# A change to a kernel

A Trainium2 kernel in raw Bass. Each change is traced through the code before it is run; then its result is given, and at the end why.

## The inputs

The reference program's inputs, by name, type and shape:

~~~text
x: float32 [32, 128, 1024]
ctx_4096: float32 [32, 128, 1024]
L0_xattn_Wq: float32 [64, 128]
L0_xattn_bq: float32 [64]
L0_xattn_Wk: float32 [64, 128]
L0_xattn_bk: float32 [64]
L0_xattn_Wv: float32 [128, 128]
L0_xattn_bv: float32 [128]
L0_ffn_weight: float32 [1024, 1024]
L0_ffn_bias: float32 [1024]
L0_ffn_gate_w: float32 [8, 1024]
L0_ffn_in_channel_scale: float32 [8, 1024]
L0_ffn_out_channel_scale: float32 [8, 1024]
L1_xattn_Wq: float32 [1024, 1024]
L1_xattn_bq: float32 [1024]
L1_xattn_Wk: float32 [1024, 1024]
L1_xattn_bk: float32 [1024]
L1_ffn_A: float32 [8, 16, 1024]
L1_ffn_B: float32 [8, 1024, 16]
L1_ffn_Wr: float32 [8, 1024]
L1_ffn_br: float32 [8]
~~~

## The kernel

This version passes the check below. Parts that the changes do not touch are left out, as marked.

~~~python
from contextlib import ExitStack
import concourse.bass as bass
from concourse import mybir
F32 = mybir.dt.float32
F32R = mybir.dt.float32r
ALU = mybir.AluOpType
ACT = mybir.ActivationFunctionType
AX_X = mybir.AxisListType.X
P = 128
HALF = 512
EPS = 1e-5
class Steps:
    def __init__(self, sem, per):
        self.sem, self.per = sem, per
# ... lines 15 to 22 left out
def build(nc, x, ctx_, wq0, bq0, wk0, bk0, wv0, bv0, w_ffn, b_ffn, gate, ics, ocs,
          wq1, bq1, wk1, bk1, a1, b1, wr1, br1, out):
    NB, S, D = x.shape
    DQK = wq0.shape[0]
# ... lines 27 to 29 left out
    T = D // P
    SCALE1 = float(D) ** -0.5
    LORA = 2.0 * E
    TS = T // 2
    assert S == P and HR == P and 2 * DQK == P and D == 2 * HALF
    top = ExitStack()
    with top:
        def sb(name, shape, dt=F32, stack=top):
            return stack.enter_context(nc.sbuf_tensor(name, shape, dt))
        def sem(name, stack=top):
            return stack.enter_context(nc.semaphore(name))
# ... lines 41 to 43 left out
        wqkT = sb("wqkT", [P, P])
# ... lines 45 to 58 left out
        with ExitStack() as before:
            ics_f = sb("ics_f", [96, D], F32, before)
            ocs_f = sb("ocs_f", [96, D], F32, before)
        ics3 = sb("ics3", [96, D], F32R)
        ocs3 = sb("ocs3", [96, D], F32R)
# ... lines 64 to 77 stand in the diff
        lowT = sb("lowT", [P, T, HR + E])
# ... lines 79 to 81 left out
        with ExitStack() as shared_memory:
            c_in = sb("c_in", [P, D], F32, shared_memory)
            xn = sb("xn", [P, D], F32, shared_memory)
        y_hi = sb("y_hi", [P, T, P], F32R)
        y_lo = sb("y_lo", [P, T, P], F32R)
        c_loaded = sem("c_loaded")
        xn_loaded = sem("xn_loaded")
        with ExitStack() as tmp:
# ... lines 90 to 98 left out
            STAGES = 4
            m_stage = sb("m_stage", [P, STAGES, HALF], F32R, tmp)
            bias_cols = sb("bias_cols", [P, 2 * T], F32, tmp)
            scale_hi = bias_rows[64:96, :]
            bank = [tmp.enter_context(nc.psum_tensor(f"setup{i}", [P, HALF], F32)) for i in range(8)]
# ... lines 104 to 124 left out
            m_hi_made = sem("m_hi_made", tmp)
# ... lines 126 to 130 left out
            m_stored = [sem(f"m_stored{i}", tmp) for i in range(STAGES)]
            f_order = list(range(TS, T)) + list(range(TS))
# ... lines 133 to 141 left out
            def columns(i):
                return slice((i % 2) * HALF, (i % 2 + 1) * HALF)
            def key_columns(ft):
                return slice((ft % TS) * P, (ft % TS + 1) * P)
            with nc.Block() as block:
                @block.sync
                def _(sp):
# ... lines 149 to 153 left out
                    for i in range(2):
                        sp.dma_start(wk_nat_late[:, i * TS:(i + 1) * TS, :],
                                     wk1[i * HALF:(i + 1) * HALF, 0:HALF].rearrange("(t p) f -> p t f", p=P)).then_inc(wk_late_in[i], 16)
# ... lines 157 to 168 left out
                    sp.dma_start(c_in[:, :], ctx_[0]).then_inc(c_loaded, 16)
                    sp.dma_start(xn[:, :], x[0]).then_inc(xn_loaded, 16)
                    for dst, src in ((bqk_col[0:DQK, :], bq0.unsqueeze(1)), (bqk_col[DQK:P, :], bk0.unsqueeze(1)),
                                     (bv_col[:, :], bv0.unsqueeze(1)), (br_rows[:, :], br1.partition_broadcast(P))):
# ... lines 173 to 181 stand in the diff
                        if (kind, i) == ("b", 1):
                            sp.wait_ge(scales_split, 6)
                            sp.dma_start(bias_rows[:, :], b_ffn.partition_broadcast(P)).then_inc(bias_rows_in, 16)
                        if (kind, i) == ("sign", T - 1):
# ... lines 186 to 192 stand in the diff
                def _(pool):
# ... lines 194 to 206 left out
                def _(act):
                    for t in range(T):
                        act.wait_ge(rows_in[t], 2 * 16)
                        nc.scalar.activation(wq_hi[:, t, :], wq_nat[:, t, :], ACT.Identity).then_inc(wq_hi_made, 1)
# ... lines 211 to 228 left out
                def _(dve):
# ... lines 230 to 272 left out
                    for n, (kind, i) in enumerate(groups):
# ... lines 274 to 288 left out
                        elif kind == "b":
                            turned = s[:, :].rearrange("q (t p) -> q t p", t=4)
                            hi, lo = (b[:, :].rearrange("q (p t) -> q t p", t=T)[:, 4 * i:4 * i + 4, :] for b in (bT_hi, bT_lo))
                            nc.vector.tensor_copy(hi, turned).then_inc(b_hi_made, 1)
                            dve.wait_ge(b_hi_made, i + 1)
                            last = nc.vector.tensor_tensor(lo, turned, hi.bitcast(F32), ALU.subtract)
                        elif kind == "bk_col":
                            nc.vector.tensor_copy(key_bias[:, :], s[:, 0:T])
                            last = nc.vector.tensor_copy(bqbk[:, :], s[:, T:T + 1])
# ... lines 298 to 304 stand in the diff
                            last = nc.vector.tensor_copy(query_bias[:, columns(i)], s[:, :])
                        last.then_inc(copied, 1)
                @block.tensor
                def _(pe):
                    mm = nc.tensor.matmul
# ... lines 310 to 402 left out
        q_hl = sb("q_hl", [P, D], F32R)
# ... lines 404 to 419 stand in the diff
        res = sb("res", [P, D])
        xnT = sb("xnT", [P, T, P])
        den_wide = xnT[:, 0:2, :].rearrange("p t c -> p (t c)")
# ... lines 423 to 450 left out
        def psum(name, shape):
            return top.enter_context(nc.psum_tensor(name, shape, F32))
        scores = [psum(f"scores{i}", [P, D]) for i in range(2)]
        acc = psum("acc", [P, D])
        shared = [psum(f"shared{i}", [P, HALF]) for i in range(2)]
# ... lines 456 to 461 left out
        normed = [sem(f"normed{i}") for i in range(4)]
        cT_done = sem("cT_done")
        qk_done = sem("qk_done")
# ... lines 465 to 467 left out
        kw_unit_done = sem("kw_unit_done")
        m_loaded = [sem(f"m_loaded{i}") for i in range(SLOTS)]
# ... lines 470 to 472 left out
        den_done = sem("den_done")
# ... lines 474 to 480 stand in the diff
        route_done = sem("route_done")
# ... lines 482 to 485 left out
        sc1_done = sem("sc1_done")
# ... lines 487 to 491 left out
        cT_hi_ready = sem("cT_hi_ready")
        cT_lo_ready = sem("cT_lo_ready")
# ... lines 494 to 500 left out
        kw_ready = sem("kw_ready")
# ... lines 502 to 505 left out
        p_summed = sem("p_summed")
# ... lines 507 to 513 stand in the diff
        biased = sem("biased")
# ... lines 515 to 540 left out
        TURN_NORM, TURN_EVICT, TURN_SOFT = 40, 4, 8
# ... lines 542 to 547 stand in the diff
            if isinstance(b, int):
# ... lines 549 to 566 stand in the diff
                        sp.dma_start(c_val[:, :], ctx_[c]).then_inc(val_loaded, 16)
# ... lines 568 to 587 stand in the diff
                        sp.dma_start(q_m[DQK:P, :].bitcast(F32), q_hl[0:DQK, :].bitcast(F32)).then_inc(doubled, 16)
                        sp.wait_ge(k_hi_ready, nth(2, b, 2))
                        sp.dma_start(k_hh[0:DQK, :].bitcast(F32), k_hh[DQK:P, :].bitcast(F32)).then_inc(doubled, 16)
# ... lines 591 to 597 stand in the diff
                iterations(sp, body)
                sp.wait_ge(stored, 16 * NB)
            @block.gpsimd
            def _(pool):
# ... lines 602 to 607 left out
                def norm_scale(i, b):
                    pool.wait_ge(var_ready[i], nth(1, b, 1))
                    pool.wait_ge(normed[i], nth(2, b - 1, 2) if i == 3 else nth(1, b - 1, 1))
                    pool_norm[i].begin(b)
# ... lines 612 to 618 stand in the diff
                        pool.wait_ge(out_ready, nth(2, c - 1, 2))
                        nc.gpsimd.tensor_tensor(res[:, :], x1[:, :], bias_rows[:, :], ALU.add).then_inc(biased, 1)
                    if chain:
                        norm_scale(2, c)
                    if prepare:
                        norm_scale(0, b)
                    if prepare and not attend:
                        constants()
                    if chain:
                        norm_scale(3, c)
                    if attend:
                        norm_scale(1, a)
                iterations(pool, body)
            @block.scalar
            def _(act):
                def normalize(i, b, to, src, columns=slice(0, D)):
                    act.wait_ge(shift_ready[i], nth(1, b, 1))
                    nc.scalar.activation(to[:, columns], src[:, columns], ACT.Identity, bias=shift[i][:, :],
                                         scale=rstd[i][:, :]).then_inc(normed[i], 1)
                def normalize_half(i, b, h, to, src):
                    act.wait_ge(shift_ready[i], nth(1, b, 1))
                    nc.scalar.activation(to[:, half(h)], src[:, half(h)], ACT.Identity, bias=shift[i][:, :],
                                         scale=rstd[i][:, :]).then_inc(normed[i], 1)
                def first_rows(c, banks):
                    act.wait_ge(xnT_done[1], nth(2, c, 1))
                    nc.scalar.activation(tile4(xnT, 0), banks[0], ACT.Identity).then_inc(xnT_a_ready[1], 1)
                    act.wait_ge(xnT_done[1], nth(2, c, 2))
                    nc.scalar.activation(tile4(xnT, 1), banks[1], ACT.Identity).then_inc(xnT_b_ready[1], 1)
                def evict_den(a, h):
                    act.wait_ge(den_turned, nth(2, a, h + 1))
                    act.wait_ge(x1_ready, nth(2, a - 1, 2))
                    nc.scalar.activation(den_rows[:, half(h)], scores[1][:, half(h)], ACT.Identity).then_inc(den_rows_ready, 1)
# ... lines 651 to 657 stand in the diff
                        normalize(1, c, xn_1, x1)
                        act.wait_ge(low_done, nth(1, c - 1, 1))
                        first_rows(c, (shared[0][:, :], shared[1][:, :]))
                    if chain:
                        act.wait_ge(gate_done, nth(1, c, 1))
                        nc.scalar.activation(gate_parts[:, :], shared[0][:, 0:P], ACT.Identity).then_inc(gate_parts_ready, 1)
                        act.wait_ge(r_max_ready, nth(1, c, 1))
                        nc.scalar.activation(r_exp[0][:, :], shared[0][:, P:P + E], ACT.Exp, bias=r_max[0][:, :],
                                             accum_out=r_sum[0][:, :]).then_inc(r_exp_ready, 1)
                        act.wait_ge(routeT_done, nth(1, c, 1))
# ... lines 668 to 676 stand in the diff
                            act.wait_ge(ffn_done, nth(2, c - 1, 2))
                            nc.scalar.activation(tile4(y_hi, h), tile4(xnT, h), ACT.Identity).then_inc(y_hi_ready, 1)
                    if chain:
                        for h in range(2):
                            act.wait_ge(oscale_done, nth(2, c, h + 1))
# ... lines 682 to 689 stand in the diff
                        if attend:
# ... lines 691 to 693 left out
                            nc.scalar.activation(prob[s % 2][:, :], scores[s % 2][:, :], ACT.Exp).then_inc(exp_ready, 1)
# ... lines 695 to 700 stand in the diff
                            nc.scalar.activation(p_hi[s % 2][:, :], prob[s % 2][:, :], ACT.Identity).then_inc(p_hi_ready, 1)
                        if chain and s == 3:
                            act.wait_ge(x2_ready, nth(2, c, 2))
                            normalize(2, c, xn_2, res, slice(0, D) if attend else half(0))
                        if chain and s == 6:
                            act_chain.begin(c)
                            act.wait_ge(s_max_ready, nth(1, c, 1))
                            act_chain.chain(act, nc.scalar.activation(r_bias[:, :], r_max[1][:, :], ACT.Identity, scale=SCALE1))
                            act_chain.end()
# ... lines 710 to 721 stand in the diff
                            nc.scalar.activation(q_hl[0:DQK, half(h)], scores[0][0:DQK, half(h)], ACT.Identity,
                                                 bias=bqk_col[0:DQK, :]).then_inc(q_hi_ready, 1)
                            nc.scalar.activation(k_hh[DQK:P, half(h)], scores[0][DQK:P, half(h)], ACT.Identity,
# ... lines 725 to 736 stand in the diff
# ... lines 737 to 744 left out
                    if chain:
                        act.wait_ge(sc1_done, nth(1, c, 1))
                        transposed_half(3, c)
                    if attend and not prepare:
                        act.wait_ge(xnT_done[3], nth(2, c, 2))
                        nc.scalar.activation(tile4(xnT, 1), shared[1][:, :], ACT.Identity).then_inc(xnT_b_ready[3], 1)
# ... lines 751 to 770 left out
            def _(dve):
# ... lines 772 to 809 left out
                def x1_half(a, h):
                    dve.wait_ge(den_rows_ready, nth(2, a, h + 1))
                    dve_attend.chain(dve, nc.vector.tensor_tensor(den_rows[:, half(h)], acc[:, half(h)], den_rows[:, half(h)], ALU.mult))
                    nc.vector.scalar_tensor_tensor(x1[:, half(h)], den_rows[:, half(h)], bv_col[:, :], x1[:, half(h)],
                                                   ALU.add, ALU.add).then_inc(x1_ready, 1)
                def y_remainder(c, h):
                    dve.wait_ge(y_hi_ready, nth(2, c, h + 1))
                    dve.wait_ge(ffn_done, nth(2, c - 1, 2))
                    nc.vector.tensor_tensor(tile4(y_lo, h), tile4(xnT, h), tile4(y_hi, h).bitcast(F32),
                                            ALU.subtract).then_inc(y_lo_ready, 1)
                def results(c, products):
                    dve.wait_ge(stored, nth(16, c - 1, 16))
                    dve.wait_ge(lora_scale_ready, nth(1, c, 1))
                    for h in range(2):
# ... lines 824 to 841 stand in the diff
# ... lines 842 to 896 left out
                    for s in range(T):
# ... lines 898 to 924 left out
                        if prepare and s == 3:
                            dve.wait_ge(xn_loaded, nth(16, b, 16))
                            dve_prepare.begin(b)
                            statistics(dve_prepare, 0, b, xn)
                            dve_prepare.end()
                        if chain and s == 4:
# ... lines 931 to 938 stand in the diff
                    if chain:
                        for h in (1, 0):
                            dve.wait_ge(att_done, nth(2, c, 2 - h))
                            nc.vector.scalar_tensor_tensor(res[:, half(h)], shared[h][:, :], r_inv[1][:, :], res[:, half(h)],
                                                           ALU.mult, ALU.add).then_inc(x3_ready, 1)
# ... lines 944 to 952 left out
                    if prepare:
                        for h in range(2):
# ... lines 955 to 957 left out
                            nc.vector.scalar_tensor_tensor(q_hl[DQK:P, half(h)], scores[0][0:DQK, half(h)], bqk_col[0:DQK, :],
                                                           q_hl[0:DQK, half(h)].bitcast(F32), ALU.add,
# ... lines 960 to 970 stand in the diff
# ... lines 971 to 1018 left out
            def _(pe):
                mm = nc.tensor.matmul
# ... lines 1021 to 1023 left out
                def transposes(h, src, semaphore, bank=None):
                    bank = shared[h][:, :] if bank is None else bank
                    for j in range(4):
                        t = 4 * h + j
                        last = nc.tensor.transpose(bank[:, j * P:(j + 1) * P], src[:, t * P:(t + 1) * P], ident[:, :])
                    last.then_inc(semaphore, 1)
# ... lines 1030 to 1034 left out
                def query_scores(a, t):
# ... lines 1036 to 1042 left out
                        pe.wait_ge(row_max, nth(8, a, t - 1))
# ... lines 1044 to 1061 stand in the diff
                def feed_forward(h, fs):
                    for f in fs:
                        mm(shared[h][:, :], y_hi[:, f, :], signT[:, f, half(h)], start=f == 0, stop=False)
                        last = mm(shared[h][:, :], y_lo[:, f, :], signT[:, f, half(h)], start=False, stop=f == T - 1)
# ... lines 1066 to 1094 left out
                def out_products(c, banks):
                    pe.wait_ge(lowT_hi_ready, nth(1, c, 1))
                    mm(banks[0], lowT_hi[:, :], bT_hi[:, half(0)], start=True, stop=False)
                    mm(banks[0], lowT_hi[:, :], bT_lo[:, half(0)], start=False, stop=False)
                    pe.wait_ge(lowT_lo_ready, nth(1, c, 1))
                    mm(banks[0], lowT_lo[:, :], bT_hi[:, half(0)], start=False, stop=True).then_inc(out_done, 1)
# ... lines 1101 to 1108 stand in the diff
                            query_scores(a, t)
                        if chain and attend and t == 1:
                            pe.wait_ge(normed[1], nth(1, c, 1))
                            for h in range(2):
# ... lines 1113 to 1119 stand in the diff
                                if r == 1:
# ... lines 1121 to 1143 left out
                            keep_busy(TURN_SOFT)
# ... lines 1145 to 1156 stand in the diff
                        pe.wait_ge(row_max, nth(8, a, 8))
                        nc.tensor.transpose(scores[0][0:T, 0:P], neg_max[:, :], ident[:, :]).then_inc(max_turned, 1)
# ... lines 1159 to 1178 left out
                    for s in range(T):
                        if attend and s + 2 < T:
                            key_scores(a, s + 2)
                        if chain and s == 3:
                            pe.wait_ge(normed[2], nth(1, c, 1))
# ... lines 1184 to 1187 left out
                        if chain and s == 4:
# ... lines 1189 to 1223 stand in the diff
                            for p, first in ((p_sum, True), (prob[1], False)):
                                for g in range(4):
# ... lines 1226 to 1235 stand in the diff
                        if attend:
# ... lines 1237 to 1249 left out
                    if chain:
                        for h in range(2):
                            if last_chain and h == 1:
# ... lines 1253 to 1259 stand in the diff
                        values(0, a)
# ... lines 1261 to 1263 left out
                    if chain:
                        pe.wait_ge(xnT_a_ready[3], nth(1, c, 1))
                        for f in range(T):
                            if f == TS:
                                pe.wait_ge(xnT_b_ready[3], nth(1, c, 1))
# ... lines 1269 to 1275 stand in the diff
                        keep_busy(TURN_SOFT)
                        pe.wait_ge(den_rows_ready, nth(2, a, 2))
                        pe.wait_ge(normed[1], nth(1, a, 1))
                        transposes(0, xn_1, xnT_done[1], scores[1][:, half(0)])
                        pe.wait_ge(other_half, 1)
                        transposes(1, xn_1, xnT_done[1], scores[1][:, half(1)])
                    if chain:
# ... lines 1283 to 1289 stand in the diff
_INS = ['x', 'ctx_4096', 'L0_xattn_Wq', 'L0_xattn_bq', 'L0_xattn_Wk', 'L0_xattn_bk', 'L0_xattn_Wv', 'L0_xattn_bv',
# ... lines 1291 to 1306 left out
~~~

## The check

Each version is built for the chip and then run in the instruction-level simulator with its race detector on. The run must end, and the outputs must be finite and agree with the reference within bounds. A version can fail by a data race, a semaphore race, a deadlock, NaN or inf, wrong values, a read of memory that it has not written, or a refusal by the build. The simulator fills memory that was never written with NaN and refuses most reads of bytes that still belong to an earlier tile. The race detector takes semaphore waits and drains, with what follows from them, as order. Queue order serves between TensorE's matmuls and transposes, except in the row-tile case below; on another engine it does not order a compute instruction's write after an earlier compute instruction's read, whatever the distance. It also counts as data races, when nothing orders them, two engines on one PSUM bank and 32-partition quadrant, reads included; two matmuls from different row tiles of one tiling mode into one bank and quadrant; and two Pool instructions in which different Q7 cores both read or both write the same 16 partitions, the cores being counted from each operand's start partition. A wait on an engine's compute instruction covers its earlier compute instructions. Most reads of SBUF or PSUM bytes last written under another tensor's name are refused, padding included.

## Change 1, to the kernel above

~~~diff
--- before.py
+++ after.py
@@ -64,14 +64,21 @@
         bias_rows = sb("bias_rows", [P, D])
         with ExitStack() as before:
             wk_hi = sb("wk_hi", [P, T, T, P], F32R, before)
-        m_hi = sb("m_hi", [P, T, D], F32R)
-        with ExitStack() as before:
-            wk_nat_late = sb("wk_nat_late", [P, T, HALF], F32, before)
-        with ExitStack() as before:
-            wk_lo_late = sb("wk_lo_late", [P, T, HALF], F32R, before)
+        with ExitStack() as whole:
+            m_hi = sb("m_hi", [P, T, D], F32R, whole)
+            with ExitStack() as before:
+                wk_nat_late = sb("wk_nat_late", [P, T, HALF], F32, before)
+            with ExitStack() as before:
+                wk_lo_late = sb("wk_lo_late", [P, T, HALF], F32R, before)
         SLOTS = 8
-        m_ring = sb("m_ring", [P, SLOTS, HALF], F32R)
-        m_low = nc.dram_tensor("m_low", [2 * T, P, HALF], F32, kind="Internal").ap()
+        UNITS = 16
+        m_ring = sb("m_ring", [P, SLOTS, 2, 2, P], F32R)
+        cT_hi = sb("cT_hi", [P, T, 2, P], F32R)
+        cT_lo = sb("cT_lo", [P, T, 2, P], F32R)
+        kwT = sb("kwT", [P, T, 2, P])
+        kw_first = sb("kw_first", [P, TS, 2, P])
+        c_odd = sb("c_odd", [P, D])
+        m_units = nc.dram_tensor("m_units", [2, TS, TS, P, 2, 2, P], F32, kind="Internal").ap()
         key_bias = sb("key_bias", [P, T])
         query_bias = sb("query_bias", [P, D])
         bqbk = sb("bqbk", [P, 1])
@@ -173,9 +180,15 @@
                         sp.dma_start(dst, src).then_inc(small_in, 16)
                     for n, (kind, i) in enumerate(groups):
                         if kind == "m":
+                            g = f_order[i // 2]
                             sp.wait_ge(copied, evicted_by_dve(n + 1))
-                            sp.dma_start(m_low[(i % 2) * T + f_order[i // 2]],
-                                         m_stage[:, i % STAGES, :].bitcast(F32)).then_inc(m_stored[i % STAGES], 16)
+                            sp.wait_ge(m_hi_made, i + 1)
+                            sp.dma_start(m_units[i % 2, :, g // 2, :, 0, g % 2, :].rearrange("f p c -> p f c"),
+                                         m_hi[:, g, columns(i)].rearrange("p (f c) -> p f c", f=TS).bitcast(F32)
+                                         ).then_inc(m_stored[i % STAGES], 16)
+                            sp.dma_start(m_units[i % 2, :, g // 2, :, 1, g % 2, :].rearrange("f p c -> p f c"),
+                                         m_stage[:, i % STAGES, :].rearrange("p (f c) -> p f c", f=TS).bitcast(F32)
+                                         ).then_inc(m_stored[i % STAGES], 16)
                         if (kind, i) == ("m", T - 1):
                             sp.wait_ge(filled, T)
                             sp.dma_start(wf_nat[:, :, :], w_ffn[0:HALF, :].rearrange("(t p) h -> p t h", p=P)).then_inc(wf_in, 16)
@@ -186,7 +199,7 @@
                             sp.wait_ge(filled, n + 1)
                             sp.dma_start(wf_nat[:, :, :], w_ffn[HALF:D, :].rearrange("(t p) h -> p t h", p=P)).then_inc(wf_in, 16)
                     for s in range(STAGES):
-                        sp.wait_ge(m_stored[s], 16 * 2 * T // STAGES)
+                        sp.wait_ge(m_stored[s], 32 * 2 * T // STAGES)
                     sp.wait_ge(bias_rows_in, 16)
                     sp.wait_ge(small_in, 9 * 16)
                 @block.gpsimd
@@ -298,7 +311,7 @@
                         elif kind == "m":
                             dve.wait_ge(m_hi_made, i + 1)
                             if i >= STAGES:
-                                dve.wait_ge(m_stored[i % STAGES], 16 * (i // STAGES))
+                                dve.wait_ge(m_stored[i % STAGES], 32 * (i // STAGES))
                             last = nc.vector.tensor_tensor(m_stage[:, i % STAGES, :], s[:, :],
                                                            m_hi[:, f_order[i // 2], columns(i)].bitcast(F32), ALU.subtract)
                         else:
@@ -404,16 +417,12 @@
         q_m = sb("q_m", [P, D], F32R)
         k_hh = sb("k_hh", [P, D], F32R)
         k_l1 = sb("k_l1", [P, D], F32R)
-        cT_hi = sb("cT_hi", [P, T, P], F32R)
-        cT_lo = sb("cT_lo", [P, T, P], F32R)
         neg_max = sb("neg_max", [P, T])
         prob = [sb(f"prob{i}", [P, D]) for i in range(2)]
         p_hi = [sb(f"p_hi{i}", [P, D], F32R) for i in range(2)]
         p_lo = [sb(f"p_lo{i}", [P, D], F32R) for i in range(2)]
         p_sum = sb("p_sum", [P, D])
         x1 = sb("x1", [P, D])
-        kw = x1
-        kwT = sb("kwT", [P, T, P])
         den_inv = sb("den_inv", [P, T])
         den_rows = prob[0]
         unread = prob[1]
@@ -474,7 +483,8 @@
         den_wide_ready = sem("den_wide_ready")
         den_cols_done = sem("den_cols_done")
         den_turned = sem("den_turned")
-        kwT_done = sem("kwT_done")
+        kw_moved = sem("kw_moved")
+        c_odd_loaded = sem("c_odd_loaded")
         xnT_done = [None] + [sem(f"xnT_done{i}") for i in (1, 2, 3)]
         gate_done = sem("gate_done")
         gate_parts_ready = sem("gate_parts_ready")
@@ -507,7 +517,6 @@
         den_inv_ready = sem("den_inv_ready")
         den_rows_ready = sem("den_rows_ready")
         x1_ready = sem("x1_ready")
-        kwT_ready = sem("kwT_ready")
         key_col_ready = sem("key_col_ready")
         xnT_a_ready = [None] + [sem(f"xnT_a_ready{i}") for i in (1, 2, 3)]
         xnT_b_ready = [None] + [sem(f"xnT_b_ready{i}") for i in (1, 2, 3)]
@@ -542,6 +551,12 @@
         KW_UNITS = (4, 5, 6, 7, 10, 11, 13, 14, 16)
         def half(h):
             return slice(h * HALF, (h + 1) * HALF)
+        def of_pair(buf, j, h):
+            return buf[:, 4 * h:4 * h + 4, j, :]
+        def bank4(bank):
+            return bank[:, :].rearrange("p (t c) -> p t c", t=4)
+        def turned_contexts(k, n):
+            return 2 * k + n
         def tile4(buf, h):
             return buf[:, 4 * h:4 * h + 4, :].rearrange("p t c -> p (t c)")
         def nth(per, b, n):
@@ -549,18 +564,21 @@
                 return max(0, per * min(b, NB - 1) + n)
             return b * per + n
         def iterations(engine, body):
-            for k in range(3):
-                body(k, True, k >= 1, k >= 2)
-            with engine.Fori(3, NB) as k:
-                body(k, True, True, True)
-            body(NB, False, True, True)
-            body(NB + 1, False, False, True)
+            for k in range(4):
+                body(k, k % 2, True, k >= 1, k >= 2)
+            with engine.Fori(4, NB - 1, 2) as k:
+                body(k, 0, True, True, True)
+                body(k + 1, 1, True, True, True)
+            body(NB, 0, False, True, True)
+            body(NB + 1, 1, False, False, True)
         with nc.Block() as block:
             @block.sync
             def _(sp):
-                def low_unit(u):
-                    sp.dma_start(m_ring[:, u % SLOTS, :].bitcast(F32), m_low[u]).then_inc(m_loaded[u % SLOTS], 16)
-                def body(k, prepare, attend, chain):
+                def key_unit(part, u):
+                    sp.dma_start(m_ring[:, u % SLOTS, :, :, :].rearrange("p e g c -> p (e g c)").bitcast(F32),
+                                 m_units[part, u // TS, u % TS].rearrange("p e g c -> p (e g c)")
+                                 ).then_inc(m_loaded[u % SLOTS], 16)
+                def body(k, odd, prepare, attend, chain):
                     b, a, c = k, k - 1, k - 2
                     if chain:
                         sp.wait_ge(att_done, nth(2, c - 1, 2))
@@ -568,20 +586,29 @@
                     if attend:
                         for u in range(12, 16):
                             sp.wait_ge(kw_unit_done, nth(16, a, u - SLOTS + 1))
-                            low_unit(u)
+                            key_unit(1 - odd, u)
+                    if prepare and not odd:
+                        sp.wait_ge(qk_done, nth(2, b - 1, 2))
+                        sp.dma_start(c_odd[:, :], ctx_[b + 1]).then_inc(c_odd_loaded, 16)
                     if prepare:
                         for u in range(SLOTS):
                             if attend:
                                 sp.wait_ge(kw_unit_done, nth(16, a, u + SLOTS + 1))
-                            low_unit(u)
+                            key_unit(odd, u)
                     if prepare and attend:
                         sp.wait_ge(ffn_done, nth(2, c, 2))
-                        sp.wait_ge(cT_done, nth(2, b - 1, 2))
-                        sp.dma_start(c_in[:, :], ctx_[b]).then_inc(c_loaded, 16)
+                        if not odd:
+                            sp.dma_start(c_in[:, :], ctx_[b]).then_inc(c_loaded, 16)
                         sp.wait_ge(v_done, nth(2, b - 1, 2))
                         sp.dma_start(xn[:, :], x[b]).then_inc(xn_loaded, 16)
-                    if attend:
-                        sp.wait_ge(kwT_done, nth(2, a, 2))
+                    if attend and odd:
+                        sp.wait_ge(kw_ready, nth(2, a, 2))
+                        sp.wait_ge(sc1_done, nth(1, c, 1))
+                        sp.dma_start(kwT[:, 0:TS, :, :].rearrange("p f j s -> p (f j s)"),
+                                     kw_first[:, :, :, :].rearrange("p f j s -> p (f j s)")).then_inc(kw_moved, 16)
+                    if attend:
+                        sp.wait_ge(biased, nth(1, c, 1))
+                        sp.wait_ge(normed[1], nth(1, c, 1))
                         sp.dma_start(x1[:, :], x[a]).then_inc(x1_loaded, 16)
                     if prepare:
                         sp.wait_ge(q_hi_ready, nth(2, b, 2))
@@ -591,7 +618,7 @@
                     if prepare:
                         for u in range(8, 12):
                             sp.wait_ge(kw_unit_done, nth(16, b, u - SLOTS + 1))
-                            low_unit(u)
+                            key_unit(odd, u)
                     if chain:
                         sp.wait_ge(out_ready, nth(2, c, 2))
                         sp.dma_start(out[c], result[:, :]).then_inc(stored, 16)
@@ -612,7 +639,7 @@
                     pool_norm[i].chain(pool, nc.gpsimd.tensor_tensor(rstd[i][:, :], var_eps[i][:, :], minus_half[:, :], ALU.pow))
                     nc.gpsimd.tensor_tensor(shift[i][:, :], neg_mean[i][:, :], rstd[i][:, :], ALU.mult).then_inc(shift_ready[i], 1)
                     pool_norm[i].end()
-                def body(k, prepare, attend, chain):
+                def body(k, odd, prepare, attend, chain):
                     b, a, c = k, k - 1, k - 2
                     if chain:
                         pool.wait_ge(x1_ready, nth(2, c, 2))
@@ -651,7 +678,22 @@
                 def transposed_half(i, c):
                     act.wait_ge(xnT_done[i], nth(2, c, 1))
                     nc.scalar.activation(tile4(xnT, 0), shared[0][:, :], ACT.Identity).then_inc(xnT_a_ready[i], 1)
-                def body(k, prepare, attend, chain):
+                def turned_keys(a, odd, h):
+                    act.wait_ge(kw_unit_done, nth(16, a, 8 * h + 8))
+                    if odd:
+                        act.wait_ge(sc1_done, nth(1, a - 2, 1))
+                    else:
+                        act.wait_ge(kw_moved, nth(8, a, 0))
+                    for f in range(2 * h, 2 * h + 2):
+                        to = kwT[:, TS + f, :, :] if odd else kw_first[:, f, :, :]
+                        last = nc.scalar.activation(to.rearrange("p j s -> p (j s)"), acc[:, f * 2 * P:(f + 1) * 2 * P], ACT.Identity,
+                                                    bias=key_bias[:, TS * odd + f:TS * odd + f + 1])
+                    last.then_inc(kw_ready, 1)
+                def context_rounded(k, j, h, n):
+                    act.wait_ge(cT_done, turned_contexts(k, n))
+                    act.wait_ge(kw_unit_done, nth(16, k - 1, 16))
+                    nc.scalar.activation(of_pair(cT_hi, j, h), bank4(shared[h]), ACT.Identity).then_inc(cT_hi_ready, 1)
+                def body(k, odd, prepare, attend, chain):
                     b, a, c = k, k - 1, k - 2
                     if chain and attend:
                         act.wait_ge(xnT_done[3], nth(2, c - 1, 2))
@@ -668,9 +710,7 @@
                         act.wait_ge(oscale_done, nth(2, c - 1, 2))
                         nc.scalar.activation(route3T[:, :], shared[1][0:96, 0:P], ACT.Identity).then_inc(routeT_ready, 1)
                     if attend:
-                        act.wait_ge(kw_unit_done, nth(16, a, 8))
-                        act.wait_ge(biased, nth(1, a - 1, 1))
-                        nc.scalar.activation(kw[:, half(0)], acc[:, half(0)], ACT.Identity).then_inc(kw_ready, 1)
+                        turned_keys(a, 1 - odd, 0)
                     if chain:
                         for h in range(2):
                             act.wait_ge(y_ready, nth(2, c, h + 1))
@@ -682,8 +722,7 @@
                             act.wait_ge(stored, nth(16, c - 1, 16))
                             nc.scalar.activation(oscale[:, half(h)], shared[h][:, :], ACT.Identity).then_inc(oscale_ready, 1)
                     if attend:
-                        act.wait_ge(kw_unit_done, nth(16, a, 16))
-                        nc.scalar.activation(kw[:, half(1)], acc[:, half(1)], ACT.Identity).then_inc(kw_ready, 1)
+                        turned_keys(a, 1 - odd, 1)
                     for s in range(T):
                         if chain and s == 1:
                             act.wait_ge(key_col_ready, nth(1, c, 1))
@@ -695,6 +734,8 @@
                         if chain and s == 4:
                             act.wait_ge(y_lo_ready, nth(2, c, 2))
                             transposed_half(2, c)
+                        if chain and prepare and not odd and s == 6:
+                            context_rounded(k, 1, 1, 1)
                         if attend:
                             act.wait_ge(exp_ready, nth(8, a, s + 1))
                             act.wait_ge(pv_done, nth(8, a, s - 1))
@@ -710,12 +751,15 @@
                             act.wait_ge(attnT_done, nth(1, c - 1, 1))
                             nc.scalar.activation(attn[:, :], shared[0][:, 0:P], ACT.Exp, bias=r_bias[:, :], scale=SCALE1,
                                                  accum_out=r_sum[1][:, :]).then_inc(attn_ready, 1)
-                        if prepare and attend and s == 6:
+                        if prepare and attend and s == 6 and (odd or not chain):
                             normalize(0, b, xn, xn)
                         if chain and s == 6:
                             act.wait_ge(attnT_done, nth(1, c, 1))
                             act.wait_ge(att_done, nth(2, c - 1, 2))
                             nc.scalar.activation(attnT[:, :], shared[1][:, 0:P], ACT.Identity).then_inc(attnT_ready, 1)
+                        if chain and prepare and not odd and s == 6:
+                            context_rounded(k, 1, 0, 2)
+                            normalize(0, b, xn, xn)
                     if prepare:
                         for h in range(2):
                             act.wait_ge(qk_done, nth(2, b, h + 1))
@@ -725,12 +769,12 @@
                                                  bias=bqk_col[DQK:P, :]).then_inc(k_hi_ready, 1)
                     if prepare and not attend:
                         normalize(0, b, xn, xn)
-                    if prepare:
-                        act.wait_ge(cT_done, nth(2, b, 1))
-                        act.wait_ge(kw_unit_done, nth(16, b - 1, 16))
-                        nc.scalar.activation(tile4(cT_hi, 0), shared[0][:, :], ACT.Identity).then_inc(cT_hi_ready, 1)
-                        act.wait_ge(cT_done, nth(2, b, 2))
-                        nc.scalar.activation(tile4(cT_hi, 1), shared[1][:, :], ACT.Identity).then_inc(cT_hi_ready, 1)
+                    if prepare and not attend:
+                        context_rounded(k, 1, 1, 1)
+                        context_rounded(k, 1, 0, 2)
+                    if prepare and not odd:
+                        context_rounded(k, 0, 0, 3)
+                        context_rounded(k, 0, 1, 4)
                     if attend and not prepare:
                         evict_den(a, 0)
                         evict_den(a, 1)
@@ -824,18 +868,16 @@
                         dve.wait_ge(out_done, nth(2, c, h + 1))
                         nc.vector.scalar_tensor_tensor(result[:, half(h)], products[h], r_inv[2][:, :], res[:, half(h)],
                                                        ALU.mult, ALU.add).then_inc(out_ready, 1)
-                def keys_turned(a, h):
-                    dve.wait_ge(sc1_done, nth(1, a - 1, 1))
-                    dve.wait_ge(kwT_done, nth(2, a, 2 - h))
-                    nc.vector.tensor_tensor(kwT[:, 4 * h:4 * h + 4, :], shared[h][:, :].rearrange("p (t c) -> p t c", t=4),
-                                            key_bias[:, 4 * h:4 * h + 4].unsqueeze(2).to_broadcast([P, 4, P]),
-                                            ALU.add).then_inc(kwT_ready, 1)
+                def context_remainder(k, j, h, n):
+                    dve.wait_ge(cT_hi_ready, turned_contexts(k, n))
+                    nc.vector.tensor_tensor(of_pair(cT_lo, j, h), bank4(shared[h]), of_pair(cT_hi, j, h).bitcast(F32),
+                                            ALU.subtract).then_inc(cT_lo_ready, 1)
                 def half_of_x2(c, h):
                     dve.wait_ge(ffn_done, nth(2, c, h + 1))
                     dve.wait_ge(oscale_ready, nth(2, c, h + 1))
                     dve_chain.chain(dve, nc.vector.tensor_tensor(oscale[:, half(h)], shared[h][:, :], oscale[:, half(h)], ALU.mult))
                     nc.vector.tensor_tensor(res[:, half(h)], res[:, half(h)], oscale[:, half(h)], ALU.add).then_inc(x2_ready, 1)
-                def body(k, prepare, attend, chain):
+                def body(k, odd, prepare, attend, chain):
                     b, a, c = k, k - 1, k - 2
                     if chain:
                         dve_chain.begin(c)
@@ -931,8 +973,8 @@
                             dve.wait_ge(sc1_done, nth(1, c, 1))
                             nc.vector.tensor_reduce(r_max[1][:, :], shared[0][:, 0:P], AX_X, ALU.max,
                                                     negate=True).then_inc(s_max_ready, 1)
-                        if attend and s in (4, 6):
-                            keys_turned(a, (6 - s) // 2)
+                        if chain and prepare and not odd and s in (5, 6):
+                            context_remainder(k, 1, 6 - s, s - 4)
                         if chain and s == 6:
                             dve.wait_ge(attn_ready, nth(1, c, 1))
                             dve_chain.chain(dve, nc.vector.reciprocal(r_inv[1][:, :], r_sum[1][:, :]))
@@ -960,11 +1002,12 @@
                                                            ALU.subtract).then_inc(q_ready, 1)
                     if attend and not prepare:
                         denominators_inverse(a)
-                    if prepare:
-                        for h in range(2):
-                            dve.wait_ge(cT_hi_ready, nth(2, b, h + 1))
-                            nc.vector.tensor_tensor(tile4(cT_lo, h), shared[h][:, :], tile4(cT_hi, h).bitcast(F32),
-                                                    ALU.subtract).then_inc(cT_lo_ready, 1)
+                    if prepare and not attend:
+                        context_remainder(k, 1, 1, 1)
+                        context_remainder(k, 1, 0, 2)
+                    if prepare and not odd:
+                        context_remainder(k, 0, 0, 3)
+                        context_remainder(k, 0, 1, 4)
                     if attend:
                         dve.wait_ge(pv_done, nth(8, a, 8))
                         dve.wait_ge(x1_loaded, nth(16, a, 16))
@@ -1044,18 +1087,23 @@
                     for h in range(2):
                         last = mm(scores[t % 2][:, half(h)], q_hl[:, t * P:(t + 1) * P], k_hh[:, half(h)], start=True, stop=True)
                     last.then_inc(maxscores_done, 1)
-                def keys_through_queries(a, units):
+                def keys_through_queries(a, odd, units):
                     for u in units:
-                        h, f = u // T, u % T
+                        f = u // TS
                         if u == 0:
                             pe.wait_ge(x1_ready, nth(2, a - 1, 2))
-                            pe.wait_ge(cT_hi_ready, nth(2, a, 2))
-                            pe.wait_ge(cT_lo_ready, nth(2, a, 2))
-                        mm(acc[:, half(h)], cT_hi[:, f, :], m_hi[:, f, half(h)], start=f == 0, stop=False)
-                        mm(acc[:, half(h)], cT_lo[:, f, :], m_hi[:, f, half(h)], start=False, stop=False)
+                            pe.wait_ge(cT_hi_ready, turned_contexts(a - odd, 4))
+                            pe.wait_ge(cT_lo_ready, turned_contexts(a - odd, 4))
                         pe.wait_ge(m_loaded[u % SLOTS], nth(32, a, 16 * (u // SLOTS + 1)))
-                        mm(acc[:, half(h)], cT_hi[:, f, :], m_ring[:, u % SLOTS, :], start=False,
-                           stop=f == T - 1).then_inc(kw_unit_done, 1)
+                        to = acc[:, f * 2 * P:(f + 1) * 2 * P]
+                        for j in range(2):
+                            g = 2 * (u % TS) + j
+                            hi, lo = m_ring[:, u % SLOTS, 0, j, :], m_ring[:, u % SLOTS, 1, j, :]
+                            rows_hi, rows_lo = (rows[:, g, :, :].rearrange("p j s -> p (j s)") for rows in (cT_hi, cT_lo))
+                            mm(to, hi, rows_hi, start=g == 0, stop=False)
+                            mm(to, hi, rows_lo, start=False, stop=False)
+                            last = mm(to, lo, rows_hi, start=False, stop=g == T - 1)
+                        last.then_inc(kw_unit_done, 1)
                 def out_scale(c, h):
                     pe.wait_ge(y_ready, nth(2, c, h + 1))
                     mm(shared[h][:, :], route3T[:, :], ocs3[:, half(h)], start=True, stop=True).then_inc(oscale_done, 1)
@@ -1101,8 +1149,9 @@
                     mm(banks[1], lowT_hi[:, :], bT_hi[:, half(1)], start=True, stop=False)
                     mm(banks[1], lowT_hi[:, :], bT_lo[:, half(1)], start=False, stop=False)
                     mm(banks[1], lowT_lo[:, :], bT_hi[:, half(1)], start=False, stop=True).then_inc(out_done, 1)
-                def body(k, prepare, attend, chain):
+                def body(k, odd, prepare, attend, chain):
                     b, a, c = k, k - 1, k - 2
+                    ahead = chain and prepare and not odd
                     last_chain = chain and not attend
                     for t in range(T):
                         if attend:
@@ -1113,7 +1162,7 @@
                                 pe.wait_ge(out_ready, nth(2, c - 1, h + 1))
                                 transposes(h, xn_1, xnT_done[1])
                         if attend and t == 2:
-                            keys_through_queries(a, range(KW_UNITS[2], KW_UNITS[3]))
+                            keys_through_queries(a, 1 - odd, range(KW_UNITS[2], KW_UNITS[3]))
                         if chain and t == 2:
                             pe.wait_ge(xnT_a_ready[1], nth(1, c, 1))
                             for r in range(2):
@@ -1145,12 +1194,12 @@
                         if chain and t == 6:
                             out_scale(c, 0)
                         if attend and t == 3:
-                            keys_through_queries(a, range(KW_UNITS[3], KW_UNITS[3] + 1))
+                            keys_through_queries(a, 1 - odd, range(KW_UNITS[3], KW_UNITS[3] + 1))
                         if chain and t == 3:
                             pe.wait_ge(gate_parts_ready, nth(1, c, 1))
                             mm(shared[0][:, P:P + E], gate_parts[:, :], fold[:, :], start=True, stop=True).then_inc(route_done, 1)
                         if attend and t != 2:
-                            keys_through_queries(a, range(KW_UNITS[t] + (t == 3), KW_UNITS[t + 1]))
+                            keys_through_queries(a, 1 - odd, range(KW_UNITS[t] + (t == 3), KW_UNITS[t + 1]))
                         if chain and t == 6:
                             out_scale(c, 1)
                     if attend:
@@ -1189,35 +1238,43 @@
                             if last_chain:
                                 keep_busy(TURN_EVICT)
                             pe.wait_ge(xnT_a_ready[2], nth(1, c, 1))
-                            pe.wait_ge(kwT_ready, nth(2, c, 2))
+                            if not odd:
+                                pe.wait_ge(kw_moved, nth(8, c, 16))
                             pe.wait_ge(key_col_ready, nth(1, c, 1))
                             for f in range(T):
                                 if f == TS:
                                     pe.wait_ge(xnT_b_ready[2], nth(1, c, 1))
-                                mm(shared[0][:, 0:P], xnT[:, f, :], kwT[:, f, :], start=f == 0, stop=False)
+                                mm(shared[0][:, 0:P], xnT[:, f, :], kwT[:, f, odd, :], start=f == 0, stop=False)
                             mm(shared[0][:, 0:P], key_col[:, :].to_broadcast([P, P]), ident[:, :], start=False,
                                stop=True).then_inc(sc1_done, 1)
-                        if attend and s == 4:
-                            transposes(1, kw, kwT_done)
+                        if ahead and s == 4:
+                            pe.wait_ge(c_odd_loaded, nth(8, b, 16))
+                            transposes(1, c_odd, cT_done)
                         if chain and s == 6:
                             if last_chain:
                                 keep_busy(TURN_SOFT)
                             pe.wait_ge(attn_ready, nth(1, c, 1))
-                            pe.wait_ge(kwT_ready, nth(2, a, 1))
+                            if ahead:
+                                pe.wait_ge(cT_lo_ready, turned_contexts(b, 1))
                             nc.tensor.transpose(shared[1][:, 0:P], attn[:, :], ident[:, :]).then_inc(attnT_done, 1)
-                        if attend and s == 6:
-                            transposes(0, kw, kwT_done)
+                        if ahead and s == 6:
+                            transposes(0, c_odd, cT_done)
                         if chain and s == 7:
                             pe.wait_ge(attnT_ready, nth(1, c, 1))
                             pe.wait_ge(val_loaded, nth(16, c, 16))
                             mm(shared[1][:, :], attnT[:, :], c_val[:, half(1)], start=True, stop=True).then_inc(att_done, 1)
-                            pe.wait_ge(kwT_ready, nth(2, a, 2))
+                            if ahead:
+                                pe.wait_ge(cT_lo_ready, turned_contexts(b, 2))
                             mm(shared[0][:, :], attnT[:, :], c_val[:, half(0)], start=True, stop=True).then_inc(att_done, 1)
                         if prepare and s == 7:
-                            pe.wait_ge(c_loaded, nth(16, b, 16))
+                            if odd:
+                                pe.wait_ge(c_odd_loaded, nth(8, b, 8))
+                            else:
+                                pe.wait_ge(c_loaded, nth(8, b, 16))
                             pe.wait_ge(exp_ready, nth(8, a, 7))
                             for h in range(2):
-                                mm(scores[0][:, half(h)], wqkT[:, :], c_in[:, half(h)], start=True, stop=True).then_inc(qk_done, 1)
+                                mm(scores[0][:, half(h)], wqkT[:, :], (c_odd if odd else c_in)[:, half(h)],
+                                   start=True, stop=True).then_inc(qk_done, 1)
                         if attend and s == 7:
                             pe.wait_ge(p_summed, nth(6, a, 6))
                             pe.wait_ge(exp_ready, nth(8, a, 8))
@@ -1226,10 +1283,15 @@
                                     last = mm(scores[1][32 * g:32 * g + 32, 0:2 * P], ones[:, :], p[:, g * 2 * P:(g + 1) * 2 * P],
                                               start=first, stop=not first, tile_position=(0, 32 * g))
                             last.then_inc(den_done, 1)
-                        if prepare and s == 7:
+                        if prepare and not attend and s == 7:
+                            pe.wait_ge(c_odd_loaded, 16)
+                            transposes(1, c_odd, cT_done)
+                            transposes(0, c_odd, cT_done)
+                        if prepare and not odd and s == 7:
                             pe.wait_ge(x3_ready, nth(2, c, 2))
-                            pe.wait_ge(kwT_ready, nth(2, a, 2))
                             for h in range(2):
+                                if not attend:
+                                    pe.wait_ge(cT_lo_ready, 2 - h)
                                 transposes(h, c_in, cT_done)
                         if attend and s == 7 and prepare:
                             denominator_columns(a)
@@ -1253,7 +1315,8 @@
                                 pe.wait_ge(other_half, 3)
                             else:
                                 pe.wait_ge(normed[3], nth(2, c, h + 1))
-                            pe.wait_ge(cT_lo_ready, nth(2, b, h + 1))
+                            if prepare and not odd:
+                                pe.wait_ge(cT_lo_ready, turned_contexts(b, 3 + h))
                             transposes(h, xn_3, xnT_done[3])
                     if prepare:
                         pe.wait_ge(normed[0], nth(1, b, 1))
@@ -1269,7 +1332,7 @@
                             last = mm(shared[0][:, 0:HR + E], xnT[:, f, :], lowT[:, f, :], start=f == 0, stop=f == T - 1)
                         last.then_inc(low_done, 1)
                     if prepare:
-                        keys_through_queries(b, range(0, 3))
+                        keys_through_queries(b, odd, range(0, 3))
                     if last_chain:
                         keep_busy(TURN_SOFT)
                     if attend and not prepare:
@@ -1283,7 +1346,7 @@
                         pe.wait_ge(low_ready, nth(1, c, 1))
                         nc.tensor.transpose(shared[1][:, 0:P], low[:, :], ident[:, :]).then_inc(lowT_done, 1)
                     if prepare:
-                        keys_through_queries(b, range(3, KW_UNITS[0]))
+                        keys_through_queries(b, odd, range(3, KW_UNITS[0]))
                     if chain and not (attend and not prepare):
                         out_products(c, (shared[0][:, :], shared[1][:, :]))
                 iterations(pe, body)
~~~

### Trace

1. Hunks in order.
 - `m_hi` moves into stack `whole`; `m_ring`, `cT_hi`, `cT_lo`, `kwT`, `kw_first`, `c_odd` follow it; DRAM `m_units` replaces `m_low`.
 - Setup SP: two stores per "m" group; the `m_stored` counts double.
 - The later `cT_*`, `kw`, `kwT` allocations go. Semaphores `kw_moved`, `c_odd_loaded` replace `kwT_done`, `kwT_ready`.
 - Helpers and `iterations`: `odd`, and a loop with step 2.
 - SP: `key_unit`, `c_odd` load, `c_in` on even bodies, `kwT` move, new `x1` waits. Pool: signature only.
 - ACT: `turned_keys`, `context_rounded`. DVE: `context_remainder`.
 - PE: products give turned keys in `acc`; transposes of `c_odd` and `c_in`; sc1 reads `kwT[:, f, odd, :]`.

2. Placement, per partition from start X of `m_hi`. Setup: `m_hi` takes 8*1024*4 = 32 KiB, and the two late buffers take 16 KiB at X+32K, up to X+48K. Main: `m_ring` 8*2*2*128*4 = 16 KiB, `cT_hi` 8, `cT_lo` 8, `kwT` 8, `kw_first` 4, `c_odd` 4, also 48 KiB. `key_bias` follows at X+48K, as it did before (32+16). So nothing kept from setup shares these bytes. Later allocations shrink by 12 KiB. Each new name is written first: `m_ring` and `c_odd` by DMA, `cT_*` by ACT and DVE, `kwT` and `kw_first` by step 6.

3. Setup stores. For i=0, g = f_order[0] = 4: `m_hi[:, 4, 0:512]` splits into f=4, c=128 and goes to `m_units[0, :, 2, :, 0, 0, :]`. Sixteen i cover part, g//2 and g%2; e is 0 and 1; f, p, c are whole, so all DRAM bytes are written. Can `m_stage` be overwritten early? i=4 waits `32 * (4 // 4)` = 32, both DMAs of i=0 in full. The end waits for 32*16/4 = 128 = 4 uses * 32. The Trainium skill's DMA page warns that a shared semaphore can fill from a later DMA. Here the slot's next pair follows `copied`, which follows DVE's wait, and 32 needs both parts complete.

4. Products. Unit u: f=u//4, g=2*(u%4)+j, matching `m_units[part, u // TS, u % TS]`. `hi.T @ rows` gives feature c by (context, row), 256 columns, legal. hi*hi, hi*lo and lo*hi are as before. f=0 and f=1 share bank 0 of `acc`. Does f=1's start spoil f=0? The PSUM page says `first_mm` clears bits, not data; f=0 stopped at u=3, so its sums stay. f=2 begins at u=8 in bank 1. ACT reads bank 0 after `nth(16, a, 8 * h + 8)`, h=0: unit 7 done, PE then only in bank 1. u=0 of the next item waits for `x1_ready` as before.

5. Ring. `m_loaded` is waited at 32a+16 or 32a+32, two loads per slot and item. Loads 0..7 for b wait for unit u+8 of a; loads 8..15 wait for unit u-8. Unit 3 runs at the end of body k with part odd; units 4..15 run in body k+1 with `1 - odd`, the same part; SP's loads 12..15 also take `1 - odd`.

6. Keys through time. Pair (2,3): a=2 is evicted in body 3 into `kw_first`, a=3 in body 4 into `kwT[:, 4:8]`. SP in body 3 waits for `kw_ready` 2*2+2 = 6 and `sc1_done` nth(1,1,1) = 2, then moves; `kw_moved` becomes 32. Body 4, c=2: PE waits for nth(8,2,16) = 32. Are the features 512..1023 ordered? PE has no `kw_ready` wait printed there, but `xnT_a_ready[2]` is incremented by an ACT instruction at s==4, later than `turned_keys` on the same engine, and such a wait covers earlier ones. Body 5, c=3 reads `kwT[:, f, 1, :]`, already awaited. Overwrites: the move in body 5 waits for `sc1_done` 4; ACT in body 6 (a=5) waits for nth(1,3,1) = 4; `kw_first` at a=4 waits for `kw_moved` 32. First trips: a=0 waits 0, a=1 waits 0, body 1 has sc1 wait 0. The bias column `TS * odd + f` is the feature tile.

7. Contexts. Counts per pair are 4, so 2k+n for even k. Body 0: PE turns `c_odd` (h=1 then 0), then `c_in` h=0 waits for `cT_lo_ready` 2, which covers both banks. ACT and DVE follow order 1,2,3,4 with (1,1),(1,0),(0,0),(0,1). Body 2: `c_odd_loaded` nth(8,2,16) = 32; `c_loaded` 32, from setup and body 2. Body 3's qk waits for nth(8,3,8) = 32. The `c_odd` refill in body 4 waits for `qk_done` nth(2,3,2) = 8, later than all its reads. `cT_hi` is overwritten in body 2 after `kw_unit_done` nth(16,1,16) = 32; DVE's `cT_lo` write inherits it through `cT_hi_ready`.

8. Banks `shared` in body 2. At s==4 `c_odd` goes to shared[1] after `xnT_b_ready[2]`. ACT reads, then DVE, then PE's attn transpose waits for `cT_lo_ready` 5. shared[0] is turned at s==6 after `attn_ready` (ACT read it); the att product waits for `cT_lo_ready` 6. `c_in` waits for `x3_ready`; `xn_3` waits for 3+h. In odd bodies the attn transpose follows `xnT_b_ready[2]`, and `xn_3` follows `normed[3]`, which comes after the statistics of x3.

9. Is there a cycle? DVE at s=5 waits for ACT's rounding at s=6, placed before p_hi(6). ACT needs cT_done 5 from PE at s=4 and exp(6), which follows from DVE work no later than the part of its loop body before line 924. That part is left out; p_lo(5) needs p_hi(5), already issued. PE s=6 needs `attn_ready` and DVE's s=5 remainder, then transposes shared[1] and shared[0]; ACT evicts `attnT`, rounds, normalizes; DVE s=6 continues. No printed edge runs back. SP's later wait for `sc1_done` delays `x1`, needed only at the tail; `xn`, `c_in`, `c_val` and units 12..15 are issued before it.

10. Aliases. `c_in` and `y_hi` share bytes. The even load waits for `ffn_done(c)`; `y_hi` of the next body follows ACT's wait on cT_done 2k+4, after both readings of `c_in`. Dropping the `cT_done` wait at SP is covered because ffn of this body is later on PE than the transposes of two bodies earlier. `x1` is no longer `kw`: its load waits for `biased` (Pool's read) and `normed[1]` (ACT's read), and the latter comes after DVE's statistics. DVE's tail reads after `x1_loaded`.

11. Loop. 0..3 unrolled, then pairs from 4 while k < NB-1, then NB with 0 and NB+1 with 1. This is complete for the NB = 32 of the inputs, which is even. Body NB has `ahead` false, and sc1 waits for 8(NB-2)+16 = 8*NB, the NB/2 moves.

12. Weighing. The counts, address reuse and bank handovers agree, and no fault was met. The riskiest new access is sc1's read of `kwT[:, TS + f]`, closed by `pe.wait_ge(xnT_a_ready[2], nth(1, c, 1))`, with the moved half closed by `pe.wait_ge(kw_moved, nth(8, c, 16))`. What remains open is the unseen DVE lines. The forecast is a pass.

Verdict before the run: it passes the check (chance of passing: 80 in 100).

### Result

The version passed the check. It also gave the right result on a Trainium2 chip.

## Why change 1 passed

A near version failed with a semaphore race:

~~~text
SemaphoreRace: SP (I-109) increments semaphore 137:m_stored0 from 32 to 48 and is not ordered after DVE (I-453)'s wait for it >= 32, which can be met by SP (I-93) (incremented it to 16), SP (I-95) (incremented it to 32) and also by SP (I-95) (incremented it to 32) and this update: on hardware the wait may pass after either.
~~~

From that version to this one:

~~~diff
--- before.py
+++ after.py
@@ -182,9 +182,9 @@
                         if kind == "m":
                             g = f_order[i // 2]
+                            sp.wait_ge(copied, evicted_by_dve(n + 1))
                             sp.wait_ge(m_hi_made, i + 1)
                             sp.dma_start(m_units[i % 2, :, g // 2, :, 0, g % 2, :].rearrange("f p c -> p f c"),
                                          m_hi[:, g, columns(i)].rearrange("p (f c) -> p f c", f=TS).bitcast(F32)
                                          ).then_inc(m_stored[i % STAGES], 16)
-                            sp.wait_ge(copied, evicted_by_dve(n + 1))
                             sp.dma_start(m_units[i % 2, :, g // 2, :, 1, g % 2, :].rearrange("f p c -> p f c"),
                                          m_stage[:, i % STAGES, :].rearrange("p (f c) -> p f c", f=TS).bitcast(F32)
~~~

The tightest place is the shared semaphore `m_stored[i % STAGES]`, which now takes two stores per "m" group. DVE reuses a `m_stage` slot after `dve.wait_ge(m_stored[i % STAGES], 32 * (i // STAGES))`; for i=4 that is 32, the two stores of i=0. The increments of slot 0's next stores, for i=4, must be ordered after that wait or after the two increments that it counts.

Here `sp.wait_ge(copied, evicted_by_dve(n + 1))` stands before both stores. It makes SP wait for DVE's subtraction of the same group, which DVE issues after its wait for 32. So the increment from 32 to 48 is ordered after the wait.

In the near version the `m_hi` store stood before that wait and needed only `sp.wait_ge(m_hi_made, i + 1)`. The store of i=4 could then run ahead of DVE's wait. The message names this: SP (I-109) takes `m_stored0` from 32 to 48, unordered after DVE's wait for 32. The DMA page gives the chip-side reason: engines post their +1 separately, so increments of the later store can fill a wait before an earlier DMA has landed. The race rule is in the message.

The trace in hindsight. The forecast was right. Step 3 decided it: "Here the slot's next pair follows `copied`, which follows DVE's wait". The near version breaks exactly that. Step 3's sixteen "m" groups agree with `32 * 2 * T // STAGES` = 128. Step 9 leaned on DVE lines left out between its per-s waits, and step 11 on an even NB; the pass settles both for the NB that was run, an odd NB is not run.

To carry over. When a second DMA is added to a slot's semaphore, check that each of its increments, not just the last, is ordered after the consumer's wait on the previous round, or after the increments which that wait counts.
